# A change to a kernel

A Trainium2 kernel in Tile for eight cores. Each change is traced through the code before it is run; then its result is given, and at the end why.

## The inputs

From the reference program:

~~~python
kernel_name = 'mk_conv_seq_d1_conv_nchw1024_6e6e71'
_drawn_inputs = setup_float32
def setup_float32(seed: int = 0):
    np.random.seed(seed)
    _w = jnp.asarray
    def _rec_inputs():
        import jax
        import jax.numpy as jnp
        _gk = jax.random.key(0)
        x = -0.000125 + 0.9999 * jax.random.normal(jax.random.fold_in(_gk, 1), (32, 1024, 32, 32), jnp.float32)
        return x
    x = _rec_inputs()
    def _L0_conv_setup():
        import jax, jax.numpy as jnp
        import numpy as np
        HPLANES = 256
        def _maxpool2(x):
            B, C, H, W = x.shape
            return x.reshape(B, C, H // 2, 2, W // 2, 2).max(axis=(3, 5))
        key = jax.random.key(0)
        ks = jax.random.split(key, 5)
        B, C, H, W = (32, 1024, 32, 32)
        hp = HPLANES
        std = 0.01
        return {'x': jax.random.normal(ks[0], (B, C, H, W), jnp.float32), 'theta_w': jax.random.normal(ks[1], (hp, C), jnp.float32) * std, 'theta_b': jnp.zeros((hp,), jnp.float32), 'phi_w': jax.random.normal(ks[2], (hp, C), jnp.float32) * std, 'phi_b': jnp.zeros((hp,), jnp.float32), 'g_w': jax.random.normal(ks[3], (hp, C), jnp.float32) * std, 'g_b': jnp.zeros((hp,), jnp.float32), 'z_w': jax.random.normal(ks[4], (C, hp), jnp.float32) * std, 'z_b': jnp.zeros((C,), jnp.float32)}
    _L0_conv_all = _L0_conv_setup()
    _L0_conv_in = {k: v for k, v in _L0_conv_all.items() if k in ('theta_w', 'theta_b', 'phi_w', 'phi_b', 'g_w', 'g_b', 'z_w', 'z_b', )}
    del _L0_conv_all
    return {
        "x": x,
        "L0_conv_theta_w": _L0_conv_in["theta_w"],
        "L0_conv_theta_b": _L0_conv_in["theta_b"],
        "L0_conv_phi_w": _L0_conv_in["phi_w"],
        "L0_conv_phi_b": _L0_conv_in["phi_b"],
        "L0_conv_g_w": _L0_conv_in["g_w"],
        "L0_conv_g_b": _L0_conv_in["g_b"],
        "L0_conv_z_w": _L0_conv_in["z_w"],
        "L0_conv_z_b": _L0_conv_in["z_b"],
    }
def setup_float32(seed=0):
    import zlib
    import numpy as np
    out = dict(_drawn_inputs(seed))
    spreads = {'L0_conv_theta_b': (0.0, 0.8),
     'L0_conv_phi_b': (0.0, 0.8),
     'L0_conv_g_b': (0.0, 0.467),
     'L0_conv_z_b': (0.0, 0.1)}
    factors = {'L0_conv_theta_w': 8.0, 'L0_conv_phi_w': 8.0}
    for name, (base, spread) in spreads.items():
        noise = np.random.default_rng([zlib.crc32(name.encode()), seed]).standard_normal(out[name].shape)
        drawn = base * np.exp(spread * noise) if base else spread * noise
        out[name] = jnp.asarray(drawn.astype(out[name].dtype))
    for name, factor in factors.items():
        out[name] = (out[name] * factor).astype(out[name].dtype)
    return out
def setup_inputs():
    return {k: jnp.asarray(v).astype(jnp.bfloat16) for k, v in setup_float32(0).items()}
~~~

## The kernel

This version passes the check below.

~~~python
from concourse import mybir, bass
from concourse.libnrt import PhysicalAddress, logical_to_physical_core_id
from concourse.kernels.custom_comms.operand import get_peer_info
from concourse.masks import make_identity
ET = mybir.EngineType
AF = mybir.ActivationFunctionType
ALU = mybir.AluOpType
AX = mybir.AxisListType
BF = mybir.dt.bfloat16
F32 = mybir.dt.float32
NSLOT = 5
NL = 4
P = 128
NJ = 8
def input_shard_spec():
    return {}
def nslots(r):
    return 2 if r == 0 else (5 if r <= 2 else 4)
def batch_of(r, s):
    if s == 4:
        return 29 + r
    return (4 * r + 28) % 32 + s
def out_order():
    first = [(0, 0, 0), (0, 0, 1)]
    for j in range(NL):
        first += [(r, 0, j) for r in range(1, 8)]
        if j == 1:
            first += [(0, 0, 2), (0, 0, 3)]
    rest = []
    for j in range(4, NJ):
        rest += [(r, 0, j) for r in (3, 4, 5, 6, 7, 0, 1, 2)]
    tail = []
    for r in range(8):
        n = (nslots(r) - 1) * NJ
        for i in range(n):
            pos = (i + 0.5) / n if r else 0.2 + 0.7 * (i + 0.5) / n
            tail.append((pos, r, 1 + i // NJ, i % NJ))
    return first, rest + [(r, s, j) for _, r, s, j in sorted(tail)]
def kernel(tc, ins, outs):
    nc = tc.nc
    out = outs[0]
    x = ins["x"]
    W = {k: ins["L0_conv_%s_w" % k] for k in ("theta", "phi", "g", "z")}
    B = {k: ins["L0_conv_%s_b" % k] for k in ("theta", "phi", "g", "z")}
    pid = nc.partition_id()
    with (
        tc.sbuf_pool(name="const", bufs=1) as cp,
        tc.sbuf_pool(name="xs", bufs=1) as xp_pool,
        tc.sbuf_pool(name="land", bufs=1) as lp,
        tc.sbuf_pool(name="work", bufs=2) as wk,
        tc.psum_pool(name="ps", bufs=2) as ps,
    ):
        land = {(r, l): lp.tile([P, 1024], BF, name="land_%d_%d" % (r, l)) for r in range(1, 8) for l in range(NL)}
        lands = [land[r, l][:] for r in range(1, 8) for l in range(NL)]
        ident = cp.tile([P, P], BF, name="ident")
        make_identity(nc, ident[:])
        xt = [xp_pool.tile([P, 8, 1024], BF, name="xt%d" % s) for s in range(NSLOT)]
        for s in (2, 3):
            nc.gpsimd.memset(xt[s][:].rearrange("p c n -> p (c n)").bitcast(mybir.dt.uint32), 0)
        engines = {ET.PE, ET.Activation, ET.DVE, ET.SP}
        with tc.manual_schedule(engines=engines):
            cur, advance = setup(tc, nc, ins, W, B, x, pid, cp, wk, ps, xt, ident)
        with tc.collective(replica_groups=[list(range(8))], shared_outs=lands, sems=8 * NL) as cc:
            first, rest = out_order()
            exchange(tc, nc, cc, x, out, xt, land, lands, first, True)
            with tc.manual_schedule(engines={ET.PE, ET.Activation, ET.DVE}):
                advance(cur)
            exchange(tc, nc, cc, x, out, xt, land, lands, rest, False)
def load(eng, x, xt, bidx, s, pieces):
    src = x[bass.ds(bidx, 1)].rearrange("b (k p) h w -> p (b k) (h w)", p=P)
    for c, n in pieces:
        eng.dma_start(out=xt[s][:, c : c + n, :], in_=src[:, c : c + n, :])
def setup(tc, nc, ins, W, B, x, pid, cp, wk, ps, xt, ident):
    brow = cp.tile([12, P], BF, name="brow")
    gbrow = cp.tile([1, 256], BF, name="gbrow")
    ones = cp.tile([1, P], BF, name="ones")
    warm = cp.tile([P, 512], BF, name="warm")
    nc.vector.memset(warm[:], 0.0)
    nc.vector.memset(ones[:], 1.0)
    stage = xt[4][:].rearrange("p c n -> p (c n)").rearrange("p (k t c) -> p k t c", k=4, t=2)
    for i, k in enumerate(("theta", "phi", "g")):
        nc.sync.dma_start(out=stage[:, i], in_=W[k].rearrange("(t p) c -> p t c", p=P))
    for i, n, k in ((0, 2, "theta"), (2, 2, "phi"), (4, 8, "z")):
        nc.scalar.dma_start(out=brow[i : i + n, :], in_=B[k].rearrange("(t p) -> t p", p=P))
    nc.scalar.dma_start(out=gbrow[:], in_=B["g"].rearrange("(o d) -> o d", o=1))
    base = (pid * 4 + 28) % 32
    load(nc.sync, x, xt, base, 0, ((0, 2), (2, 2), (4, 2), (6, 1), (7, 1)))
    nc.sync.dma_start(out=stage[:, 3].rearrange("p t (u d) -> p (t u) d", d=256), in_=W["z"].rearrange("(t p) d -> p t d", p=P))
    load(nc.sync, x, xt, base + 1, 1, ((0, 2), (2, 2), (4, 2), (6, 2)))
    def bank(tag, shape, dt=F32, name="b"):
        return ps.tile(shape, dt, tag=tag, name=name + "_" + tag, bufs={"mm": 3, "s": 2, "pt": 2, "kv": 1}[tag])
    def warm_up(n):
        for _ in range(n):
            wp = bank("mm", [P, 512], name="wp")
            nc.tensor.matmul(wp[:], warm[:, 0:P], warm[:], start=True, stop=True)
    wT = {k: cp.tile([P, 8, 256], BF, name="wT_" + k) for k in ("theta", "phi", "g")}
    zT = cp.tile([P, 2, 1024], BF, name="zT")
    def transpose_w(i, k, on):
        for h in range(2):
            tp = bank("pt" if h else "s", [P, 4, 256], BF, name="tp")
            for c in range(4):
                for t in range(2):
                    nc.tensor.transpose(tp[:, c, t * P : (t + 1) * P], stage[:, i, t, (4 * h + c) * P : (4 * h + c + 1) * P], ident[:])
            if on[h] == "v":
                nc.vector.tensor_copy(wT[k][:, 4 * h : 4 * h + 4], tp[:])
            else:
                nc.scalar.copy(wT[k][:, 4 * h : 4 * h + 4], tp[:])
    def transpose_z(t, on="v"):
        zn = stage[:, 3].rearrange("p t (u d) -> p (t u) d", d=256)
        tp = bank("mm", [P, 8, P], BF, name="tp")
        for u in range(8):
            nc.tensor.transpose(tp[:, u], zn[:, u, t * P : (t + 1) * P], ident[:])
        (nc.vector.tensor_copy if on == "v" else nc.scalar.copy)(zT[:, t].rearrange("p (u c) -> p u c", u=8), tp[:])
    warm_up(9)
    transpose_w(0, "theta", "va")
    warm_up(2)
    transpose_w(1, "phi", "va")
    bias = cp.tile([P, 12], F32, name="bias")
    tb = cp.tile([P, 2], F32, name="tb")
    bp = bank("kv", [P, 12], BF, name="bp")
    nc.tensor.transpose(bp[:], brow[:], ident[0:12, 0:12])
    nc.vector.tensor_copy(bias[:], bp[:])
    nc.vector.tensor_scalar(tb[:], bias[:, 0:2], 1.0 / 16.0, None, op0=ALU.mult)
    transpose_w(2, "g", "aa")
    warm_up(2)
    pb, zb = bias[:, 2:4], bias[:, 4:12]
    class Slot:
        def __init__(self, s):
            self.s, self.t = s, xt[s]
            self.row = wk.tile([P, 8, 512], BF, tag="row", name="row", bufs=1)
            self.xq = wk.tile([P, 8, 256], BF, tag="xq", name="xq")
            self.q = wk.tile([P, 2, 1024], BF, tag="q", name="q")
            self.kk = wk.tile([P, 2, 256], BF, tag="kk", name="kk")
            self.vT = wk.tile([P, 2, 256], BF, tag="vT", name="vT")
            self.qps = {}
        def pool(self, c, n):
            xv = self.t[:, c : c + n].rearrange("p c (h a w) -> p (c h) a w", a=2, w=32)
            rv = self.row[:, c : c + n].rearrange("p c (h w) -> p (c h) w", w=32)
            nc.vector.tensor_tensor(rv, xv[:, :, 0], xv[:, :, 1], op=ALU.max)
            pv = self.row[:, c : c + n].rearrange("p c (n a) -> p (c n) a", a=2)
            nc.vector.tensor_tensor(self.xq[:, c : c + n].rearrange("p c n -> p (c n)"), pv[:, :, 0], pv[:, :, 1], op=ALU.max)
        def q_mm(self, nh, d, cs):
            if (nh, d) not in self.qps:
                self.qps[nh, d] = bank("mm", [P, 512], name="q")
            for c in cs:
                nc.tensor.matmul(self.qps[nh, d][:], wT["theta"][:, c, d * P : (d + 1) * P], self.t[:, c, nh * 512 : (nh + 1) * 512], start=(c == 0), stop=(c == 7))
        def q_out(self, nh, d, on="a"):
            o, i = self.q[:, d, nh * 512 : (nh + 1) * 512], self.qps[nh, d][:]
            if on == "a":
                nc.scalar.activation(o, i, AF.Identity, bias=tb[:, d : d + 1], scale=1.0 / 16.0)
            else:
                nc.vector.tensor_scalar(o, i, 1.0 / 16.0, tb[:, d : d + 1], op0=ALU.mult, op1=ALU.add)
        def q_step(self, nh, d):
            self.q_mm(nh, d, range(8))
            self.q_out(nh, d)
        def qu_mm(self, u, cs):
            if cs[0] == 0:
                qb = bank("kv", [P, 2, 256], name="qu") if u else None
                self.qps[u] = [qb[:, d] if u else bank("mm", [P, 256], name="qu%d" % d)[:] for d in range(2)]
            for c in cs:
                for d in range(2):
                    nc.tensor.matmul(self.qps[u][d], wT["theta"][:, c, d * P : (d + 1) * P], self.t[:, c, u * 256 : (u + 1) * 256], start=(c == 0 and (u == 0 or d == 0)), stop=(c == 7), skip_group_check=True)
        def qu_out(self, u, on):
            for d in range(2):
                o, i = self.q[:, d, u * 256 : (u + 1) * 256], self.qps[u][d]
                if on[d] == "a":
                    nc.scalar.activation(o, i, AF.Identity, bias=tb[:, d : d + 1], scale=1.0 / 16.0)
                else:
                    nc.vector.tensor_scalar(o, i, 1.0 / 16.0, tb[:, d : d + 1], op0=ALU.mult, op1=ALU.add)
        def k_mm(self, cs, tags=("kv", "kv")):
            if cs[0] == 0:
                kp = bank("kv", [P, 2, 256], name="k")
                self.kp = [kp[:, 0], kp[:, 1] if tags[1] == "kv" else bank(tags[1], [P, 2, 256], name="k1")[:, 1]]
                self.k2 = tags[1] != "kv"
            for c in cs:
                for d in range(2):
                    nc.tensor.matmul(self.kp[d], wT["phi"][:, c, d * P : (d + 1) * P], self.xq[:, c], start=(c == 0 and (d == 0 or self.k2)), stop=(c == 7), skip_group_check=True)
        def k_out(self, on="aa"):
            for d in range(2):
                if on[d] == "a":
                    nc.scalar.activation(self.kk[:, d], self.kp[d], AF.Identity, bias=pb[:, d : d + 1], scale=1.0)
                else:
                    nc.vector.tensor_scalar(self.kk[:, d], self.kp[d], pb[:, d : d + 1], None, op0=ALU.add)
        def k_step(self):
            self.k_mm(range(8))
            self.k_out()
        def v_mm(self, cs, tag):
            if cs[0] == 0:
                self.vps = bank(tag, [P, 2, 256], name="v")
                for m in range(2):
                    nc.tensor.matmul(self.vps[:, m], ones[:], gbrow[:], start=(m == 0), stop=False, skip_group_check=True)
            for c in cs:
                for m in range(2):
                    nc.tensor.matmul(self.vps[:, m], self.xq[:, c, m * P : (m + 1) * P], wT["g"][:, c], start=False, stop=(c == 7), skip_group_check=True)
        def v_out(self):
            nc.scalar.copy(self.vT[:], self.vps[:])
        def v_step(self):
            self.v_mm(range(8), "kv")
            self.v_out()
        def scores(self, u):
            sp = bank("s", [P, 2, 256], name="sp")
            pe = wk.tile([P, 2, 256], BF, tag="pe", name="pe", bufs=3)
            st = wk.tile([P, 8], F32, tag="st", name="st", bufs=4)
            for i in range(2):
                n0 = (u * 2 + i) * P
                for d in range(2):
                    nc.tensor.matmul(sp[:, i], self.q[:, d, n0 : n0 + P], self.kk[:, d], start=(d == 0), stop=(d == 1), skip_group_check=True)
            nc.vector.tensor_reduce(st[:, 0:2], sp[:], axis=AX.X, op=ALU.max, negate=True)
            for i in range(2):
                nc.scalar.activation(pe[:, i], sp[:, i], AF.Exp, bias=st[:, i : i + 1], scale=1.0, accum_out=st[:, 2 + i : 3 + i])
            return pe, st
        def norm(self, st):
            nc.vector.reciprocal(st[:, 4:6], st[:, 2:4])
            dg = [wk.tile([P, P], BF, tag="dg", name="dg", bufs=4) for _ in range(2)]
            for i in range(2):
                nc.vector.tensor_scalar(dg[i][:], ident[:], st[:, 4 + i : 5 + i], None, op0=ALU.mult)
            return dg
        def p_T(self, u, pe, dg, pT, on):
            tp = bank("pt", [P, 2, 256], name="tp")
            for i in range(2):
                for m in range(2):
                    nc.tensor.matmul(tp[:, m, i * P : (i + 1) * P], pe[:, i, m * P : (m + 1) * P], dg[i][:], start=True, stop=True, skip_group_check=True)
            o = pT[:, :, (u % 2) * 256 : (u % 2) * 256 + 256]
            (nc.vector.tensor_copy if on == "v" else nc.scalar.copy)(o, tp[:])
        def vp(self, pT, on):
            vv = wk.tile([P, 2, 512], BF, tag="vv", name="vv", bufs=2)
            for d in range(2):
                vps = bank("pt", [P, 512], name="vp")
                for m in range(2):
                    nc.tensor.matmul(vps[:], self.vT[:, m, d * P : (d + 1) * P], pT[:, m], start=(m == 0), stop=(m == 1))
                (nc.vector.tensor_copy if on[d] == "v" else nc.scalar.copy)(vv[:, d], vps[:])
            return vv
        def z(self, nh, ct, vv, on):
            op = bank("mm", [P, 512], name="op")
            o = self.t[:, ct, nh * 512 : (nh + 1) * 512]
            for d in range(2):
                nc.tensor.matmul(op[:], zT[:, d, ct * P : (ct + 1) * P], vv[:, d], start=(d == 0), stop=(d == 1 and on == "v"))
            if on == "v":
                nc.vector.scalar_tensor_tensor(o, op[:], zb[:, ct : ct + 1], o, op0=ALU.add, op1=ALU.add)
            else:
                nc.tensor.matmul(op[:], ident[:], o, start=False, stop=True)
                nc.scalar.activation(o, op[:], AF.Identity, bias=zb[:, ct : ct + 1], scale=1.0)
        def unit(self, u, gaps, zgap):
            pe, st = self.scores(u)
            gaps.pop(0)()
            tp = [bank("pt", [P, 256], name="tp%d" % m) for m in range(2)]
            for i in range(2):
                nc.vector.reciprocal(st[:, 4 + i : 5 + i], st[:, 2 + i : 3 + i])
                dg = wk.tile([P, P], BF, tag="dg", name="dg", bufs=4)
                nc.vector.tensor_scalar(dg[:], ident[:], st[:, 4 + i : 5 + i], None, op0=ALU.mult)
                for m in range(2):
                    nc.tensor.matmul(tp[m][:, i * P : (i + 1) * P], pe[:, i, m * P : (m + 1) * P], dg[:], start=True, stop=True, skip_group_check=True)
            pT = wk.tile([P, 2, 512], BF, tag="pT", name="pT", bufs=2)
            nc.scalar.copy(pT[:, 0, 0:256], tp[0][:])
            nc.vector.tensor_copy(pT[:, 1, 0:256], tp[1][:])
            gaps.pop(0)()
            vv = wk.tile([P, 2, 512], BF, tag="vv", name="vv", bufs=2)
            for d in range(2):
                vps = bank("pt", [P, 256], name="vp")
                for m in range(2):
                    nc.tensor.matmul(vps[:], self.vT[:, m, d * P : (d + 1) * P], pT[:, m, 0:256], start=(m == 0), stop=(m == 1))
                (nc.vector.tensor_copy if d else nc.scalar.copy)(vv[:, d, 0:256], vps[:])
            gaps.pop(0)()
            for ct in range(8):
                op = bank("s" if ct % 3 == 2 else "mm", [P, 256], name="op")
                o = self.t[:, ct, u * 256 : (u + 1) * 256]
                for d in range(2):
                    nc.tensor.matmul(op[:], zT[:, d, ct * P : (ct + 1) * P], vv[:, d, 0:256], start=(d == 0), stop=(d == 1 and ct % 2 == 1))
                if ct % 2 == 0:
                    nc.tensor.matmul(op[:], ident[:], o, start=False, stop=True)
                    nc.scalar.activation(o, op[:], AF.Identity, bias=zb[:, ct : ct + 1], scale=1.0)
                else:
                    nc.vector.scalar_tensor_tensor(o, op[:], zb[:, ct : ct + 1], o, op0=ALU.add, op1=ALU.add)
                zgap()
        def back(self, nh, gap, zgap, zon):
            pT = wk.tile([P, 2, 512], BF, tag="pT", name="pT", bufs=2)
            a = [self.scores(2 * nh + i) for i in range(2)]
            gap()
            for i in range(2):
                dg = self.norm(a[i][1])
                self.p_T(i, a[i][0], dg, pT, "av"[i])
            gap()
            vv = self.vp(pT, "av")
            gap()
            for ct in range(8):
                self.z(nh, ct, vv, zon[ct])
                zgap()
    def popper(steps):
        def f():
            if steps:
                steps.pop(0)()
        return f
    cur = Slot(0)
    kt = ("kv", "pt")
    cur.pool(0, 2)
    cur.qu_mm(0, range(0, 2))
    cur.k_mm(range(0, 2), kt)
    cur.pool(2, 2)
    cur.qu_mm(0, range(2, 4))
    cur.v_mm(range(0, 1), "mm")
    cur.k_mm(range(2, 4), kt)
    cur.pool(4, 2)
    cur.qu_mm(0, range(4, 6))
    cur.v_mm(range(1, 3), "mm")
    cur.k_mm(range(4, 6), kt)
    cur.pool(6, 1)
    cur.pool(7, 1)
    cur.qu_mm(0, range(6, 8))
    cur.k_mm(range(6, 8), kt)
    cur.qu_out(0, "av")
    cur.k_out("va")
    transpose_z(0)
    def gap0():
        transpose_z(1)
        cur.v_mm(range(3, 8), "mm")
        cur.v_out()
        cur.qu_mm(1, range(0, 2))
    cur.unit(0, [gap0, lambda: None, lambda: cur.qu_mm(1, range(2, 4))], lambda: None)
    cur.qu_mm(1, range(4, 8))
    cur.qu_out(1, "aa")
    cur.unit(1, [lambda: cur.q_step(1, 0), lambda: cur.q_mm(1, 1, range(0, 4)), lambda: cur.q_mm(1, 1, range(4, 8))], lambda: None)
    cur.q_out(1, 1, "v")
    def advance(cur):
        for s in range(NSLOT):
            nxt = Slot(s + 1) if s + 1 < NSLOT else None
            pools, fill = [], []
            if nxt:
                pools = [lambda c=c: nxt.pool(c, 2) for c in range(0, 8, 2)]
                fill = [lambda d=d: nxt.q_step(0, d) for d in range(2)] + [nxt.k_step, nxt.v_step]
            if s > 0:
                qs = [lambda d=d: cur.q_step(1, d) for d in range(2)]
                cur.back(0, popper(qs), popper(pools), "vavavava")
            else:
                for f in pools:
                    f()
            cur.back(1, popper(fill), lambda: None, "vvavvavv")
            for f in fill:
                f()
            cur = nxt
    return cur, advance
def exchange(tc, nc, cc, x, out, xt, land, lands, order, first):
    def place(s, j):
        if s == 0 and j < 4:
            return slice((j % 2) * 4, (j % 2) * 4 + 4), slice((j // 2) * 256, (j // 2 + 1) * 256)
        return slice((j % 4) * 2, (j % 4) * 2 + 2), slice((j // 4) * 512, (j // 4) * 512 + 512)
    def parts(s, j):
        cs, ns = place(s, j)
        return [xt[s][:, c, ns] for c in range(cs.start, cs.stop)]
    def peer(arm, rank):
        lg = arm.logical - arm.logical % 8 + rank
        return PhysicalAddress.from_phys(logical_to_physical_core_id(lg, arm.node_id_4), node_id=arm.node_id_4)
    recv = {(r, l): cc.sems[(r - 1) * NL + l] for r in range(1, 8) for l in range(NL)}
    credit = cc.sems[7 * NL :]
    def give(arm, r, l):
        pi = get_peer_info(arm.pa, peer(arm, r))
        one = pi.peer_dma_mask & -pi.peer_dma_mask
        cc.remote_sem_update(credit[l], pid=pi.peer_pid, routing_id=pi.peer_routing_id, dma_engine_mask=one, release=[land[r, l][:]])
    for arm in tc.SwitchCoreId([ET.Pool, ET.SP], n=128):
        me = arm.logical % 8
        with tc.manual_schedule(engines={ET.SP, ET.Pool}):
            if me == 0:
                if first:
                    cc.wait_entry_barrier(synchronizes=lands)
                for r, l in () if first else [(r, l) for l in (2, 3) for r in range(1, 8)]:
                    give(arm, r, l)
                for r, s, j in order:
                    cs, ns = place(s, j)
                    ov = out[batch_of(r, s)].rearrange("(k p) h w -> p k (h w)", p=P)[:, cs, ns]
                    if r == 0 and s == 0 and j < 2:
                        w = 4 if j else 2
                        for h in range(0, 4, w):
                            nc.sync.dma_start(out=ov[:, h : h + w], in_=xt[s][:, cs.start + h : cs.start + h + w, ns])
                        continue
                    if r == 0:
                        nc.sync.dma_start(out=ov, in_=xt[s][:, cs, ns])
                        continue
                    g = s * NJ + j
                    l = g % NL
                    buf = land[r, l][:]
                    pa = peer(arm, r)
                    n = len(parts(s, j)) * bin(get_peer_info(pa, arm.pa).peer_dma_mask).count("1")
                    cc.wait_inc(recv[r, l], n, acquire=[buf])
                    nc.sync.dma_start(out=ov, in_=buf.rearrange("p (u n) -> p u n", u=len(parts(s, j))))
                    if first and j >= 2:
                        continue
                    if g + NL < nslots(r) * NJ:
                        give(arm, r, l)
            else:
                pi = get_peer_info(arm.pa, peer(arm, 0))
                for g in range(NL) if first else range(NL, nslots(me) * NJ):
                    s, j = g // NJ, g % NJ
                    l = g % NL
                    if g >= NL:
                        cc.wait_inc(credit[l], 1, block_collective=True)
                    ps_ = parts(s, j)
                    w = 1024 // len(ps_)
                    for u, part in enumerate(ps_):
                        cc.remote_dma(land[me, l][:, u * w : (u + 1) * w], part, remote_sem=recv[me, l], pid=pi.peer_pid, routing_id=pi.peer_routing_id, dma_engine_mask=pi.peer_dma_mask)
                    if first and g in (1, 3):
                        for s2 in range(2, 3) if g == 1 else range(3, nslots(me)):
                            load(nc.gpsimd, x, xt, batch_of(me, s2), s2, ((0, 4), (4, 4)))
~~~

## The check

Each version is built for the chip and then run in the instruction-level simulator with its race detector on. The run must end, and the outputs must be finite and agree with the reference within bounds. A version can fail by a data race, a semaphore race, a deadlock, NaN or inf, wrong values, a read of memory that it has not written, or a refusal by the build. The simulator fills memory that was never written with NaN and refuses most reads of bytes that still belong to an earlier tile. Tile gives a tile its slot at its first write; tiles of one tag take their slots in the order in which the code first writes them, while other ready work may be reordered; a deadlock over slots is found when the kernel is built.

## Change 1, to the kernel above

~~~diff
--- before.py
+++ after.py
@@ -330,10 +330,7 @@
             if s > 0:
                 qs = [lambda d=d: cur.q_step(1, d) for d in range(2)]
                 cur.back(0, popper(qs), popper(pools), "vavavava")
-            else:
-                for f in pools:
-                    f()
-            cur.back(1, popper(fill), lambda: None, "vvavvavv")
+            cur.back(1, popper(fill), popper(pools), "vvavvavv" if s else "vavavava")
             for f in fill:
                 f()
             cur = nxt
~~~

### Trace

1. The diff has one hunk, in `advance`, in three parts.
   - The `else: for f in pools: f()` branch, which ran only at s = 0, is gone. It touched `nxt.row` (tag "row", bufs=1) and `nxt.xq` (tag "xq", bufs=2).
   - The second argument pair of `cur.back(1, ...)` becomes `popper(fill), popper(pools)`. The calls touch the same tiles, from inside the z loop.
   - The z engine string becomes `"vvavvavv" if s else "vavavava"`. This touches `op` banks of tag "mm" and the choice of engine at s = 0.

2. The removed branch comes first. At s = 0, `nxt = Slot(1)`, and its pools are `nxt.pool(0,2)`, `pool(2,2)`, `pool(4,2)` and `pool(6,2)`. Each writes `self.row[:, c : c + n]` and then `self.xq[:, c : c + n]` on VectorE. No other line writes `xq`; `Slot.__init__` only makes the tile. Before the change all four ran ahead of `back(1)`. The question is whether the new place still precedes every read of `nxt.xq`.

3. The readers of `nxt.xq` are `k_mm`, through the moving operand `self.xq[:, c]`, and `v_mm`, through `self.xq[:, c, m * P : (m + 1) * P]`. Both are reached from `fill`, which holds, in order, q_step(0,0), q_step(0,1), `nxt.k_step` and `nxt.v_step`.

4. Run by hand, `back(1, popper(fill), popper(pools), ...)` at s = 0 goes as follows.
   - `scores(2)` and `scores(3)` of `cur` are issued.
   - The first `gap()` pops q_step(0,0). It reads `xt[1]` and `wT["theta"]`, both written in setup, so this one is sound.
   - The two `norm` and `p_T` calls follow, and the second `gap()` pops q_step(0,1), which is equally sound.
   - `vp` follows, and the third `gap()` pops `nxt.k_step`.
   - Only after that does `for ct in range(8)` begin. `zgap()` after ct = 0, 1, 2, 3 pops pool(0,2), pool(2,2), pool(4,2) and pool(6,2).

5. So `k_step` issues `k_mm(range(8))` with `self.xq[:, c]` for c = 0..7, sixteen matmuls, while none of the four pools has been issued. Could an earlier write to this tile save it? `nxt` is made in this trip of `advance`, and setup pooled only `cur = Slot(0)`, into its own `xq` tile. `Slot(1).xq` is the second tile of a tag with two buffers, so it does not share the first one's slot. It has had no write at all.

6. Could the scheduler put the pools ahead? `advance(cur)` runs under `manual_schedule(engines={ET.PE, ET.Activation, ET.DVE})`. Dependencies come from the order in which accesses are traced, so a write traced after a read gives a write-after-read edge. It would hold pool(0,2) behind the matmuls and could not move it ahead of them. No line in the hunk orders k after the pools. The read is of a tile without a first write.

7. The later trips are checked next. At s = 1, `back(0, popper(qs), popper(pools), ...)` has eight `zgap()` calls, so the list of four is empty before `back(1)`. The new popper then finds `if steps:` false and does nothing. Trips s = 2 and s = 3 are alike. At s = 4 `nxt` is None and both lists are empty. The fault is confined to s = 0.

8. At s = 0, `v_step` runs in `for f in fill: f()`, after `back(1)` and after all four pools, so its read of `xq` is covered. Only k is early.

9. For the engine string, "a" at ct = 1, 3, 5, 7 adds `nc.tensor.matmul(op[:], ident[:], o, start=False, stop=True)` and an activation with `zb`. In the "a" path the d = 1 matmul has stop False, so the group closes at the identity matmul. `back(0)` already uses this string. The operands are bf16 in SBUF and fp32 in PSUM, and TensorE writes only PSUM, as the Trainium skill's PSUM page states. This part is legal.

10. Weighing: one fault was found, and it lies on every schedule. At s = 0, the projection `k_step` of slot 1 reads `xq` before `pool` has written any of it. If those bytes were read, NaN would pass into `kk` and the scores, but the read of unwritten memory comes first. A builder complaint about a tile with no slot is the lesser possibility. The forecast is a failure by a read of memory that was never written.

Verdict before the run: it reads memory that it has not written, or goes out of bounds (chance of passing: 3 in 100).

### Result

The version read memory that it had not written, or went out of bounds.

~~~text
concourse.bass_interp.WorkerFailure: Worker process crashed during simulation: 1 (exit code 1), 2 (exit code 1), 3 (exit code 1), 4 (exit code 1), 5 (exit code 1), 6 (exit code 1), 7 (exit code 1), 8 (exit code 1)
Worker 1 raised RuntimeError: Attempt to read data for sbuf tensor xq_4463 (id: 68) accessed memory that's uninitialized
(The other workers' errors are in this exception's `raised`, and on stderr.)
~~~

## Trying a fix

Steps 4 and 5 found it: worker 1's tensor xq_4463 (id: 68) is `nxt.xq` at s = 0, read by the third gap's `k_step`. The repair must trace all four pools before `k_step`; limiting trip 0's gaps to the q steps keeps the pools in the z loop.

~~~diff
--- before.py
+++ after.py
@@ -331,5 +331,6 @@
                 qs = [lambda d=d: cur.q_step(1, d) for d in range(2)]
                 cur.back(0, popper(qs), popper(pools), "vavavava")
-            cur.back(1, popper(fill), popper(pools), "vvavvavv" if s else "vavavava")
+            early = fill if s else [fill.pop(0), fill.pop(0)]
+            cur.back(1, popper(early), popper(pools), "vvavvavv" if s else "vavavava")
             for f in fill:
                 f()
~~~

At s = 0 the third gap finds `early` empty, four of the eight `zgap()` calls run the pools, and the trailing loop runs `k_step` and `v_step` before the next trip's scores. Later trips keep their order. Tile counts are unchanged: both steps take the one "kv" bank in turn, and "row" has no unfinished user ahead. A slot deadlock or a second fault hidden by the first is the small remaining risk. Chance of passing: 94 in 100.

The patched version passed the check.

The run confirms that the kernel passes with the pools in trip 0's z loop and `k_step` after it; the patched version was not run on a chip. The patch cures the fault and keeps the "vavavava" string. It gives up the third gap of trip 0, where `k_step` stood before the change. Later trips keep their order, and the code shows no other place to mend.

## Why change 1 failed

The deciding rule comes from the code and the message: a tile must be written before it is read, and the order in which the code issues the accesses sets which comes first. Before the change, the branch `else: for f in pools: f()` protected these lines.

A chip would be harmed too (not run): the code issues the matmuls before the writes, so slot 1's keys would come from leftover bytes.

The trace in hindsight. The forecast was right. Steps 4 and 5 decided it. One side step is loosely worded. Step 9 says "a" at ct = 1, 3, 5, 7 "adds" the identity matmul and activation; that holds for the "a" path against the "v" path, but not as a list of what the new string adds to the old one. The old "vvavvavv" already had "a" at ct = 2 and 5, so the new string adds it at 1, 3 and 7, keeps it at 5 and drops it at 2. Nothing in the verdict rests on that. The result settles step 10's doubt: the build accepted the kernel and the simulator refused the read. The patched version's pass bears out that the new string is sound.

To carry over. When producer steps and consumer steps are queued as callbacks on different hooks of one routine, list the order in which the hooks fire and check that, for each reader, the writers of the part of the tile it reads come out before it, the first trip included.
